# Opening of the attention phase: scaling and transposing the first two token tiles on the tensor engine, with a re-ordered opening schedule

A Trainium2 kernel in Tile, reviewed for correctness before it was run.

## The reference

~~~python
import numpy as np
import jax
import jax.numpy as jnp
def _softmax(x, axis=-1):
    return jax.nn.softmax(x, axis=axis)
def _gelu(x):
    return jax.nn.gelu(x, approximate=True)
def _silu(x):
    return jax.nn.silu(x)
def _sigmoid(x):
    return jax.nn.sigmoid(x)
def _layernorm(x, axis=-1, eps=1e-05):
    m = jnp.mean(x, axis=axis, keepdims=True)
    v = jnp.var(x, axis=axis, keepdims=True)
    return (x - m) / jnp.sqrt(v + eps)
def _scatter_add(tgt, idx, src, axis=0):
    return tgt.at[idx].add(src)
def _segment_sum(src, seg, n):
    return jax.ops.segment_sum(src, seg, n)
kernel_name = 'mk_adaln_d1_jaxref_r2_e56152'
def setup_inputs(seed: int=0):
    np.random.seed(seed)
    _w = jnp.asarray
    def _L0_attn_setup():
        import jax, jax.numpy as jnp
        import numpy as np
        EPS = 1e-12
        key = jax.random.key(seed)
        k1, k2 = jax.random.split(key)
        b, n, d = (4, 2048, 512)
        x = jax.random.normal(k1, (b, n, d), dtype=jnp.float32)
        W_qkva = jax.random.normal(k2, (3 * d, d), dtype=jnp.float32) * 0.02
        gamma = jnp.ones((d,), dtype=jnp.float32)
        return {'x': x, 'W_qkva': W_qkva, 'gamma': gamma}
    _L0_attn_in = _L0_attn_setup()
    def _L0_ffn_setup():
        import jax, jax.numpy as jnp
        import numpy as np
        BLOCK = 16
        _GRID = jnp.array([0.0, 0.5, 1.0, 1.5, 2.0, 3.0, 4.0, 6.0], dtype=jnp.float32)
        _MID = jnp.array([0.25, 0.75, 1.25, 1.75, 2.5, 3.5, 5.0], dtype=jnp.float32)
        def fp4_quant_dequant(x):
            shape = x.shape
            xb = x.reshape(shape[:-1] + (shape[-1] // BLOCK, BLOCK))
            scale = jnp.max(jnp.abs(xb), axis=-1, keepdims=True) / 6.0
            scale = jnp.maximum(scale, jnp.float32(1e-12))
            xn = xb / scale
            idx = jnp.searchsorted(_MID, jnp.abs(xn))
            q = _GRID[idx] * jnp.sign(xn) * scale
            return q.reshape(shape)
        def fp4_linear(x, w):
            xq = fp4_quant_dequant(x)
            wq = fp4_quant_dequant(w)
            return jnp.einsum('bsk,nk->bsn', xq, wq)
        key = jax.random.key(seed)
        k1, k2, k3, k4 = jax.random.split(key, 4)
        H, I = (512, 1408)
        x = jax.random.normal(k1, (4, 2048, H), dtype=jnp.float32)
        w_gate = jax.random.normal(k2, (I, H), dtype=jnp.float32) * 0.02
        w_up = jax.random.normal(k3, (I, H), dtype=jnp.float32) * 0.02
        w_down = jax.random.normal(k4, (H, I), dtype=jnp.float32) * 0.02
        return {'x': x, 'w_gate': w_gate, 'w_up': w_up, 'w_down': w_down}
    _L0_ffn_in = _L0_ffn_setup()
    _L0_c = _w((lambda *s: np.random.randn(*s).astype(np.float32) * 0.05)(2, 512))
    _L0_wmod = _w((lambda *s: np.random.randn(*s).astype(np.float32) * 0.05)(512, 6 * 512) * 512 ** (-0.5))
    _d = {'L0_attn_x': _L0_attn_in['x'], 'L0_attn_W_qkva': _L0_attn_in['W_qkva'], 'L0_attn_gamma': _L0_attn_in['gamma'], 'L0_ffn_w_gate': _L0_ffn_in['w_gate'], 'L0_ffn_w_up': _L0_ffn_in['w_up'], 'L0_ffn_w_down': _L0_ffn_in['w_down'], 'L0_c': _L0_c, 'L0_wmod': _L0_wmod}
    _x0 = _d['L0_attn_x']
    _d['L0_attn_x'] = jax.random.normal(jax.random.fold_in(jax.random.key(seed), 1), (2, 4096, 512), dtype=_x0.dtype)
    del _x0
    return _d
def reference(L0_attn_x, L0_attn_W_qkva, L0_attn_gamma, L0_ffn_w_gate, L0_ffn_w_up, L0_ffn_w_down, L0_c, L0_wmod):
    def _L0_attn_ref(x, W_qkva, gamma):
        import jax, jax.numpy as jnp
        import numpy as np
        EPS = 1e-12
        d = gamma.shape[0]
        scale = d ** 0.5
        norm = jnp.maximum(jnp.linalg.norm(x, axis=-1, keepdims=True), EPS)
        xn = x / norm * scale * gamma
        h = jnp.einsum('bnd,ed->bne', xn, W_qkva)
        q, kv, a = jnp.split(h, 3, axis=-1)
        a = jax.nn.sigmoid(a)
        def binop(e_i, e_j):
            a_i, kv_i = e_i
            a_j, kv_j = e_j
            return (a_j * a_i, a_j * kv_i + kv_j)
        _, y = jax.lax.associative_scan(binop, (a, kv), axis=1)
        return q * y
    def _L0_ffn_ref(x, w_gate, w_up, w_down):
        import jax, jax.numpy as jnp
        import numpy as np
        BLOCK = 16
        _GRID = jnp.array([0.0, 0.5, 1.0, 1.5, 2.0, 3.0, 4.0, 6.0], dtype=jnp.float32)
        _MID = jnp.array([0.25, 0.75, 1.25, 1.75, 2.5, 3.5, 5.0], dtype=jnp.float32)
        def fp4_quant_dequant(x):
            shape = x.shape
            xb = x.reshape(shape[:-1] + (shape[-1] // BLOCK, BLOCK))
            scale = jnp.max(jnp.abs(xb), axis=-1, keepdims=True) / 6.0
            scale = jnp.maximum(scale, jnp.float32(1e-12))
            xn = xb / scale
            idx = jnp.searchsorted(_MID, jnp.abs(xn))
            q = _GRID[idx] * jnp.sign(xn) * scale
            return q.reshape(shape)
        def fp4_linear(x, w):
            xq = fp4_quant_dequant(x)
            wq = fp4_quant_dequant(w)
            return jnp.einsum('bsk,nk->bsn', xq, wq)
        gate = fp4_linear(x, w_gate)
        y = fp4_linear(x, w_up)
        h = jax.nn.silu(gate) * y
        return fp4_linear(h, w_down)
    x = L0_attn_x
    mod = (_silu(L0_c) @ L0_wmod).reshape(L0_c.shape[0], 6, 1, -1)
    sa, ca, ga, sb, cb, gb = (mod[:, 0], mod[:, 1], mod[:, 2], mod[:, 3], mod[:, 4], mod[:, 5])
    ga = (2 * (ga >= 0) - 1) * jnp.maximum(jnp.abs(ga), 0.25)
    gb = (2 * (gb >= 0) - 1) * jnp.maximum(jnp.abs(gb), 0.25)
    h = _layernorm(x, axis=-1) * (1 + ca) + sa
    x = x + ga * _L0_attn_ref(h, L0_attn_W_qkva, L0_attn_gamma)
    h = _layernorm(x, axis=-1) * (1 + cb) + sb
    x = x + gb * _L0_ffn_ref(h, L0_ffn_w_gate, L0_ffn_w_up, L0_ffn_w_down)
    return x
_drawn_inputs = setup_inputs
def setup_inputs(seed=0):
    import zlib
    import numpy as np
    out = dict(_drawn_inputs(seed))
    spreads = {'L0_attn_gamma': (1.0, 0.6)}
    factors = {'L0_ffn_w_gate': 2.689}
    for name, (base, spread) in spreads.items():
        noise = np.random.default_rng([zlib.crc32(name.encode()), seed]).standard_normal(out[name].shape)
        drawn = base * np.exp(spread * noise) if base else spread * noise
        out[name] = jnp.asarray(drawn.astype(out[name].dtype))
    for name, factor in factors.items():
        out[name] = (out[name] * factor).astype(out[name].dtype)
    return out
~~~

## The kernel before

This version passed the check below.

~~~python
from contextlib import ExitStack
import concourse.bass as bass
import concourse.tile as tile
from concourse import mybir
from concourse._compat import with_exitstack
from concourse.masks import make_identity
F32 = mybir.dt.float32
F16 = mybir.dt.float16
BF16 = mybir.dt.bfloat16
U16 = mybir.dt.uint16
AF = mybir.ActivationFunctionType
ALU = mybir.AluOpType
AX = mybir.AxisListType
PSUM = bass.MemoryType.PSUM
DRAM = bass.MemoryType.DRAM
P = 128
D = 512
KC = D // P
B = 2
N = 4096
INTER = 1408
IC = INTER // P
QB = 16
NBX = D // QB
NBH = INTER // QB
TB = 512
BPB = N // TB
NBLK = B * BPB
NT = B * N // P
CHUNKS = [(0, 512), (512, 1024), (1024, 1408)]
WIDE = [(j, n1 - n0) for j, (n0, n1) in enumerate(CHUNKS)]
TIE = 1.0 + 3.0 * 2.0**-23
UNTIE = 1.0 - 3.0 * 2.0**-23
MAGIC = 2.0**22
FLOOR = 1.25 * MAGIC
WPEAK = 2.0**11
XGAIN = 2.0**8
@with_exitstack
def tile_adaln_block(
    ctx: ExitStack,
    tc: tile.TileContext,
    x: bass.AP,
    w_qkva: bass.AP,
    gamma: bass.AP,
    w_gate: bass.AP,
    w_up: bass.AP,
    w_down: bass.AP,
    c: bass.AP,
    wmod: bass.AP,
    out: bass.AP,
):
    nc = tc.nc
    V, A, G, T, S = nc.vector, nc.scalar, nc.gpsimd, nc.tensor, nc.sync
    const = ctx.enter_context(tc.tile_pool(name="const", bufs=1))
    work = ctx.enter_context(tc.tile_pool(name="work", bufs=2))
    small = ctx.enter_context(tc.tile_pool(name="small", bufs=3))
    dram = ctx.enter_context(tc.tile_pool(name="dram", bufs=1, space=DRAM))
    psm = ctx.enter_context(tc.tile_pool(name="psm", bufs=1, space=PSUM))
    pst = ctx.enter_context(tc.tile_pool(name="pst", bufs=2, space=PSUM))
    modd = [dram.tile([B, D], F32, name=f"modd_{s}") for s in range(6)]
    def ctile(shape, dtype, name, tag=None):
        return const.tile(shape, dtype, name=name, tag=tag or name)
    def bank(j, shape=(P, TB)):
        return psm.tile(list(shape), F32, name="mm", tag=f"mm{j}")
    def side(shape):
        return pst.tile(list(shape), F32, name="sd", tag="sd")
    mhalf = ctile([P, 4], F32, "mhalf")
    V.memset(mhalf, -0.5)
    phalf = ctile([P, 4], F32, "phalf")
    V.memset(phalf, 0.5)
    ugu = ctile([P, 2], F32, "ugu")
    ud = ctile([P, 1], F32, "ud")
    def blocks(ap):
        return ap.rearrange("p (b k) -> p b k", k=QB)
    def spread(ap, nb):
        return ap.unsqueeze(2).to_broadcast([P, nb, QB])
    def flat(ap):
        return ap.rearrange("p a d -> p (a d)")
    ring = None
    def quant(src, sb, rt, nb, hl, late=False):
        inv = small.tile([P, nb], F32, name="inv", tag=f"inv{nb}", bufs=2)
        V.reciprocal(inv, sb)
        sh = small.tile([P, nb], BF16, name="sh", tag=f"sh{nb}", bufs=2)
        A.activation(sh, sb, AF.Copy, scale=rt)
        yield
        pool, w = (ring, INTER) if nb == NBH else (work, D)
        xn = pool.tile([P, w], F32, name="xn", tag=f"xn{w}", bufs=1)[:, : nb * QB]
        V.tensor_tensor(blocks(xn), blocks(src), spread(inv, nb), ALU.mult)
        sl = small.tile([P, nb], F32, name="sl", tag=f"sl{nb}", bufs=2)
        V.scalar_tensor_tensor(
            out=sl, in0=sb, scalar=rt, in1=sh, op0=ALU.mult, op1=ALU.subtract
        )
        she = pool.tile([P, w], BF16, name="she", tag=f"she{w}", bufs=1)[:, : nb * QB]
        if not late:
            A.activation(blocks(she), spread(sh, nb), AF.Copy, scale=WPEAK)
        yield
        a = src
        A.activation(a, xn, AF.Abs, scale=MAGIC)
        if late:
            A.activation(blocks(she), spread(sh, nb), AF.Copy, scale=WPEAK)
        sle = pool.tile([P, w], F16, name="sle", tag=f"sle{w}", bufs=1)[:, : nb * QB]
        A.activation(blocks(sle), spread(sl, nb), AF.Copy, scale=WPEAK)
        yield
        V.scalar_tensor_tensor(out=xn, in0=a, scalar=FLOOR, in1=xn, op0=ALU.max, op1=ALU.add)
        yield
        nq = hl[:, 0, :]
        V.scalar_tensor_tensor(out=nq, in0=a, scalar=FLOOR, in1=xn, op0=ALU.max, op1=ALU.subtract)
        yield
        V.tensor_tensor(hl[:, 1, :], nq, sle, ALU.mult)
        yield
        V.tensor_tensor(nq, nq, she, ALU.mult)
    def run(steps):
        for _ in steps:
            pass
    def act_scales(am, nb, gain, ncol, got):
        sb = small.tile([P, nb], F32, name="sb", tag=f"sb{nb}", bufs=2)
        V.tensor_scalar(sb, am, 6e-12, TIE / 6.0, ALU.max, ALU.mult)
        rms = small.tile([P, 1], F32, name="rms", tag=f"rms{nb}")
        V.tensor_reduce(rms, sb, AX.X, ALU.max)
        rt = small.tile([P, 1], F32, name="rt", tag=f"rt{nb}")
        V.reciprocal(rt, rms)
        u = small.tile([P, ncol], F32, name="u", tag=f"u{nb}", bufs=5)
        A.activation(u, gain, AF.Copy, scale=rms)
        got += [sb, rt, u]
    def block_max(am, src):
        V.tensor_reduce(
            am, src.rearrange("p (b k) -> p b k", k=QB), AX.X, ALU.max, apply_absolute_value=True
        )
    def moments(xt):
        st = small.tile([P, 6], F32, name="st", tag="st", bufs=10)
        V.bn_stats(st, xt)
        return st
    def mean(st):
        mv = small.tile([P, 2], F32, name="mv", tag="mv", bufs=10)
        V.bn_aggr(mv, st)
        return mv
    def deviation(mv):
        rstd = small.tile([P, 1], F32, name="rstd", tag="rstd", bufs=10)
        G.tensor_scalar(rstd, mv[:, 1:2], 1e-5, None, ALU.add)
        G.tensor_tensor(rstd, rstd, mhalf[:, 0:1], ALU.pow)
        return rstd
    def center(xt, mean, scale):
        h = load_tile()
        V.scalar_tensor_tensor(
            out=h, in0=xt, scalar=mean, in1=scale, op0=ALU.subtract, op1=ALU.mult
        )
        return h
    def shift(h, rstd, by):
        V.scalar_tensor_tensor(out=h, in0=h, scalar=rstd, in1=by, op0=ALU.mult, op1=ALU.add)
    def new_hl():
        return work.tile([P, 2, D], F16, name="hl", tag="hl", bufs=4)
    def load_tile():
        return work.tile([P, D], F32, name="ld", tag="ld", bufs=6)
    pa = ExitStack()
    wpool = pa.enter_context(tc.tile_pool(name="wpool", bufs=1))
    apool = pa.enter_context(tc.tile_pool(name="apool", bufs=1))
    def atile(shape, dtype, name, bufs=1):
        return apool.tile(shape, dtype, name=name, tag=name, bufs=bufs)
    scratch = [ctile([P, INTER * KC], F32, f"scratch{j}", tag=f"weights{j}") for j in range(3)]
    def piece(j, n, w):
        return scratch[j][:, n * D : (n + w) * D]
    wm = {}
    for s, (j, n) in {1: (0, 0), 0: (0, KC), 2: (1, 0), 3: (1, KC), 4: (0, 0), 5: (0, KC)}.items():
        wm[s] = piece(j, n, KC).rearrange("p (k e) -> p k e", k=KC)
    def group(e):
        j, n = (2, 3 * e) if e < 3 else (1, 2 * KC)
        return piece(j, n, 3).rearrange("p (k f) -> p k f", k=KC)
    wq = [group(e) for e in range(KC)]
    spare = scratch[2].bitcast(BF16)[:, 18 * D : 22 * D]
    wsq = spare[:, : KC * 3 * P].rearrange("p (k f) -> p k f", k=KC)
    cT = atile([P, KC, B], F32, "cT")
    sc = atile([P, KC, B], F32, "sc")
    gT = atile([P, KC], F32, "gT")
    g2 = atile([P, KC], BF16, "g2")
    A.dma_start(gT, gamma)
    A.dma_start(cT, c)
    id2 = atile([B, B], F32, "id2")
    ident, ones = (scratch[0].bitcast(BF16)[:, 16 * D + n * P :][:, :P] for n in range(2))
    make_identity(nc, ident)
    V.memset(ones, 1.0)
    V.tensor_copy(id2, ident[:B, :B])
    warm = atile([P, 4], F32, "warm")
    A.activation(warm, mhalf, AF.Sigmoid)
    def load_mod(s, k0=0, k1=KC):
        S.dma_start(
            wm[s][:, k0:k1, :],
            wmod[k0 * P : k1 * P, s * D : (s + 1) * D].rearrange("(k p) e -> p k e", p=P),
        )
    def mod_spread(s, b, k, pm):
        T.matmul(
            pm,
            sc[:, k, b : b + 1].to_broadcast([P, P]),
            wm[s][:, k, :],
            start=k == 0 and s != 1,
            stop=k == KC - 1,
        )
    def mod_rows(*mods, pm=None):
        pm = side((P, D)) if pm is None else pm
        rows = [(s, slice(32 * n, 32 * n + B)) for n, s in enumerate(mods)]
        steps = [(k, *r) for k in range(KC) for r in rows]
        for k, s, at in steps:
            T.matmul(
                pm[at, :],
                sc[:, k, :],
                wm[s][:, k, :],
                start=k == 0,
                stop=k == KC - 1,
                tile_position=(0, at.start),
            )
        return pm, rows
    def signed_floor(dst, src, mag):
        A.activation(mag, src, AF.Abs)
        V.tensor_scalar(dst, src, 0.0, 2.0, ALU.is_ge, ALU.mult)
        V.tensor_scalar(mag, mag, 0.25, None, ALU.max)
        V.scalar_tensor_tensor(
            out=dst, in0=dst, scalar=1.0, in1=mag, op0=ALU.subtract, op1=ALU.mult
        )
    def mod_row(row, pm, s, at):
        if s == 5:
            mag = apool.tile([P, D], F32, name="mag", tag="y", bufs=3)
            signed_floor(row[at, :], pm[at, :], mag[at, :])
        else:
            A.activation(row[at, :], pm[at, :], AF.Copy, bias=1.0 if s in (1, 4) else 0.0)
    def mod_send(row, s, at):
        G.dma_start(modd[s], row[at, :])
    def new_row():
        return apool.tile([P, D], F32, name="row", tag="row", bufs=1)
    def mod_store(pm, rows):
        row = new_row()
        for s, at in rows:
            mod_row(row, pm, s, at)
            mod_send(row, s, at)
    def mod_load(s, b, tag):
        t = ctile([P, D], F32, f"mod{s}_{b}", tag=tag)
        S.dma_start(t, modd[s][b : b + 1, :].to_broadcast([P, D]))
        return t
    wqT = [wpool.tile([P, 2, KC, 3, P], F16, name=f"wqT{e}", tag=f"wqT{e}") for e in range(KC)]
    us = atile([P, KC], F32, "us")
    rs = atile([P, KC], F32, "rs")
    gs = atile([P, KC, KC], F32, "gs")
    gq = atile([P, KC, B], F32, "gq")
    def load_qkva(e, h):
        S.dma_start(wq[e][:, 2 * h : 2 * h + 2], w_qkva[e][:, 2 * h : 2 * h + 2])
    def square_gamma():
        A.activation(g2, gT, AF.Square)
    def square_qkva(e, h):
        h = slice(2 * h, 2 * h + 2)
        A.activation(wsq[:, h, :], wq[e][:, h, :], AF.Square)
    def sum_qkva(e, ps):
        for k in range(KC):
            T.matmul(
                ps,
                g2[:, k : k + 1].to_broadcast([P, P]),
                wsq[:, k, :],
                start=k == 0,
                stop=k == KC - 1,
            )
        return ps
    def top_qkva(e, ps):
        V.tensor_reduce(us[:, e : e + 1], ps, AX.X, ALU.max)
    def power_qkva(e):
        u = us[:, e : e + 1]
        G.tensor_scalar(u, u, 1e-36, 2.0**-28 / (XGAIN * XGAIN), ALU.max, ALU.mult)
        G.tensor_tensor(rs[:, e : e + 1], u, mhalf[:, :1], ALU.pow)
    def gain_qkva(e):
        V.reciprocal(us[:, e : e + 1], rs[:, e : e + 1])
    def share_qkva(e):
        G.tensor_scalar(gs[:, e, :], gT, rs[:, e : e + 1], 1.0 / XGAIN, ALU.mult, ALU.mult)
    def hi_qkva(e, k):
        A.activation(
            wqT[e][:, 0, k].rearrange("p a f -> p (a f)"),
            wq[e][:, k, :],
            AF.Copy,
            scale=gs[:, e, k : k + 1],
        )
    def lo_qkva(e, k):
        hi, lo = (wqT[e][:, n, k].rearrange("p a f -> p (a f)") for n in range(2))
        V.scalar_tensor_tensor(
            out=lo,
            in0=wq[e][:, k, :],
            scalar=gs[:, e, k : k + 1],
            in1=hi,
            op0=ALU.mult,
            op1=ALU.subtract,
        )
    PARTS = (2, 1, 0)
    xld, xstat, xh, xrows = {}, {}, {}, {}
    def norm_load(g):
        i, t = divmod(g, KC)
        if i not in xrows:
            xrows[i] = apool.tile([P, KC, D], F32, name="xr", tag="xr", bufs=4)
        xld[g] = xrows[i][:, t, :]
        b, t0 = divmod(g * P, N)
        S.dma_start(xld[g], x[b, t0 : t0 + P, :])
    def norm_moments(g):
        xstat[g] = moments(xld[g])
    def norm_mean(g):
        xstat[g] = [mean(xstat[g])]
    def norm_rstd(g):
        xstat[g].append(deviation(xstat[g][0]))
    def norm_stats(g):
        norm_mean(g)
        norm_rstd(g)
    def norm_center(g, by=None):
        xh[g] = center(xld.pop(g), xstat[g][0][:, 0:1], ca[g * P // N] if by is None else by)
    def norm_shift(g, by=None):
        shift(xh[g], xstat.pop(g)[1], sa[g * P // N] if by is None else by)
    def norm_square(g):
        h = xh[g]
        sq = work.tile([P, D], BF16, name="sq", tag="sq", bufs=1)
        ss = small.tile([P, 1], F32, name="ss", tag="ss", bufs=8)
        A.activation(sq, h, AF.Square, accum_out=ss)
        xh[g] = h, ss
    def norm_gain(g, engine=V):
        h, ss = xh[g]
        engine.tensor_scalar(ss, ss, 1e-24, 1.0 / (D * XGAIN * XGAIN), ALU.max, ALU.mult)
        rn = small.tile([P, 1], F32, name="rn", tag="rn", bufs=8)
        G.tensor_tensor(rn, ss, mhalf[:, 0:1], ALU.pow)
        xh[g] = h, rn
    def norm_hi(g):
        h, rn = xh[g]
        hl = new_hl()
        A.activation(hl[:, 0, :], h, AF.Copy, scale=rn)
        xh[g] = h, rn, hl
    def norm_low(g):
        h, rn, hl = xh[g]
        V.scalar_tensor_tensor(
            out=hl[:, 1, :], in0=h, scalar=rn, in1=hl[:, 0, :], op0=ALU.mult, op1=ALU.subtract
        )
    def norm_turn(g, xT):
        t = g % KC
        S.dma_start_transpose(xT[:, :, t * P : (t + 1) * P], flat(xh.pop(g)[2]))
    def norm_lo(g, xT):
        norm_low(g)
        norm_turn(g, xT)
    def new_xT():
        return apool.tile([P, 2 * KC, TB], F16, name="xT", tag="xT", bufs=2)
    carry = [None] * KC
    PASSES = [(0, 0), (0, 1), (1, 0)]
    FIRST = [slice(0, TB // 2), slice(TB // 2, TB)]
    def mix(i, xT, e, got):
        ps = [bank(3 * (e % 2) + j) for j in range(3)]
        got.append((i, e, ps))
        for t in FIRST if i == 0 and e == 0 else [slice(0, TB)]:
            for pp, part in zip(ps, PARTS):
                n = 0
                for k in range(KC):
                    for wp, xp in PASSES:
                        T.matmul(
                            pp[:, t],
                            wqT[e][:, wp, k, part, :],
                            xT[:, xp * KC + k, t],
                            start=n == 0,
                            stop=n == 3 * KC - 1,
                        )
                        n += 1
                yield
    def gates(i, e, ps):
        sig = apool.tile([P, TB], F32, name="sig", tag="sig", bufs=1)
        A.activation(sig, ps[0], AF.Sigmoid, scale=us[:, e : e + 1])
        return i, e, ps, sig
    def scan(i, e, ps, sig):
        y = apool.tile([P, TB], F32, name="y", tag="y", bufs=3)
        init = 0.0 if i % BPB == 0 else carry[e]
        V.tensor_tensor_scan(out=y, data0=sig, data1=ps[1], initial=init, op0=ALU.mult, op1=ALU.add)
        return i, e, ps, y
    def carry_on(i, e, ps, y):
        if i % BPB != BPB - 1:
            cy = small.tile([P, 1], F32, name="cy", tag="cy", bufs=8)
            A.copy(cy, y[:, TB - 1 : TB])
            carry[e] = cy
    def read_out(i, e, ps, y):
        b = i // BPB
        V.scalar_tensor_tensor(
            out=y, in0=ps[2], scalar=gq[:, e, b : b + 1], in1=y, op0=ALU.mult, op1=ALU.mult
        )
        return i, e, y
    def halves(i, e, y):
        yh = apool.tile([P, 2, TB], U16, name="yh", tag="yh", bufs=1)
        A.copy(yh, y.bitcast(U16).rearrange("p (t h) -> p h t", h=2))
        return i, e, y, yh
    def turned(i, e, y, yh):
        yt = apool.tile([P, 2, KC, P], U16, name="yt", tag="yt", bufs=2)
        S.dma_start_transpose(
            yt.rearrange("p h t e -> p (h t) e"), yh.rearrange("p h t -> p (h t)")
        )
        return i, e, y, yt
    def joined(i, e, y, yt):
        A.copy(
            y.bitcast(U16).rearrange("p (t e h) -> p t e h", t=KC, h=2),
            yt.rearrange("p h t e -> p t e h"),
        )
        return i, e, y
    def residual(i, e, y):
        xs = xrows[i][:, :, e * P : (e + 1) * P]
        G.tensor_tensor(xs, xs, y.rearrange("p (t e) -> p t e", t=KC), ALU.add)
        return i, e, xs
    def store(i, e, xs):
        b, t0 = divmod(i * TB, N)
        G.dma_start(
            out[b, t0 : t0 + TB, e * P : (e + 1) * P].rearrange("(t p) d -> p t d", p=P), xs
        )
    am_g = [atile([P, NBX], F32, f"amg_{i}") for i in range(IC)]
    am_u = [atile([P, NBX], F32, f"amu_{i}") for i in range(IC)]
    am_d = [[atile([P, w // QB], F32, f"amd_{i}_{j}") for j, w in WIDE] for i in range(KC)]
    gsum = atile([P, 3], F32, "gsum")
    rwk = atile([P, 3], F32, "rwk")
    def load_rows(w, i):
        wt = load_tile()
        S.dma_start(wt, w[i * P : (i + 1) * P, :])
        return wt
    def load_down(i, j):
        n0, n1 = CHUNKS[j]
        wt = load_tile()[:, : n1 - n0]
        S.dma_start(wt, w_down[i * P : (i + 1) * P, n0:n1])
        return wt
    def weight_max(wt, am, col, first):
        block_max(am, wt)
        V.tensor_scalar(am, am, 6e-12, TIE / 6.0, ALU.max, ALU.mult)
        if first:
            V.tensor_reduce(gsum[:, col : col + 1], am, AX.X, ALU.max)
        else:
            m = small.tile([P, 1], F32, name="gm", tag="gm")
            V.tensor_reduce(m, am, AX.X, ALU.max)
            V.tensor_tensor(gsum[:, col : col + 1], gsum[:, col : col + 1], m, ALU.max)
    gmax = dram.tile([P, 3], F32, name="gmax")
    peaks = []
    def collect_max():
        G.dma_start(gmax, gsum)
    def spread_max():
        gall = apool.tile([P, P, 3], F32, name="gall", tag="row", bufs=1)
        G.dma_start(gall, gmax.unsqueeze(0).to_broadcast([P, P, 3]))
        peaks.append(gall)
    def finish_max():
        gs = small.tile([P, 3], F32, name="gs", tag="gs", bufs=1)
        V.tensor_reduce(gs, peaks.pop().rearrange("p q c -> p c q"), AX.X, ALU.max)
        V.reciprocal(rwk, gs)
        un = UNTIE * UNTIE / (WPEAK * WPEAK)
        V.tensor_scalar(ugu, gs[:, 0:2], un, None, ALU.mult)
        V.tensor_scalar(ud, gs[:, 2:3], un, None, ALU.mult)
    wts = {}
    def weights(name, j, shape):
        if name not in wts:
            wts[name] = ctile(shape, F16, name, tag=f"weights{j}")
        return wts[name]
    def quant_rows(wt, i, am, col):
        dst = weights(("wgT", "wuT")[col], col, [P, 2 * KC, INTER])
        hl = new_hl()
        yield from quant(wt, am, rwk[:, col : col + 1], NBX, hl, late=True)
        S.dma_start_transpose(dst[:, :, i * P : (i + 1) * P], flat(hl))
    def wd_chunk(wp, k):
        j = k * P // 512
        n0, n1 = CHUNKS[j]
        return 2 * (n0 // P) + wp * ((n1 - n0) // P) + k - n0 // P
    def quant_down(wt, i, j):
        n0, n1 = CHUNKS[j]
        w = n1 - n0
        dst = weights("wdT", 2, [P, 2 * IC, D])
        hl = new_hl().rearrange("p a d -> p (a d)")[:, : 2 * w]
        yield from quant(
            wt,
            am_d[i][j],
            rwk[:, 2:3],
            w // QB,
            hl.rearrange("p (a d) -> p a d", a=2),
            late=True,
        )
        c = wd_chunk(0, n0 // P)
        S.dma_start_transpose(dst[:, c : c + 2 * w // P, i * P : (i + 1) * P], hl)
    plan = []
    rows = [(i, col, w, ams) for i in range(IC) for col, w, ams in ((0, w_gate, am_g), (1, w_up, am_u))]
    for n in range(0, len(rows), 2):
        plan.append([("max", r) for r in rows[n : n + 2]])
    downs = [(i, j) for i in range(KC) for j, _ in WIDE]
    for n in range(0, len(downs), 2):
        plan.append([("maxd", r) for r in downs[n : n + 2]])
    plan.append([("collect", None)])
    plan.append([("spread", None)])
    plan.append([("finish", None)])
    for n, r in enumerate(rows):
        plan.append([("rows", r)])
    for r in downs:
        plan.append([("down", r)])
    def load_units(items):
        got = []
        for kind, arg in items:
            if kind in ("max", "rows"):
                got.append((kind, arg, load_rows(arg[2], arg[0])))
            elif kind in ("maxd", "down"):
                got.append((kind, arg, load_down(*arg)))
            else:
                got.append((kind, arg, None))
        return got
    def prep_gain(e):
        u = us[:, e : e + 1]
        G.tensor_scalar(gq[:, e, :], gq[:, e, :], u, u, ALU.mult, ALU.mult)
    qx, x1s, xst, gbs = {}, {}, {}, {}
    mods = {}
    def mods_for(b):
        if b not in mods:
            mods[b] = (mod_load(4, b, f"mod_c{b}"), mod_load(3, b, f"mod_s{b}"))
        return mods[b]
    def load_x1(i):
        x1 = load_tile()
        b, t0 = divmod(i * P, N)
        S.dma_start(x1, out[b, t0 : t0 + P, :])
        return x1
    def stats_x(x1):
        sq = work.tile([P, D], BF16, name="sq", tag="sq", bufs=1)
        nm = small.tile([P, 1], F32, name="nm", tag="nm", bufs=5)
        A.activation(sq, x1, AF.Copy, scale=-1.0 / D, accum_out=nm)
        sq = work.tile([P, D], BF16, name="sq", tag="sq", bufs=1)
        ss = small.tile([P, 1], F32, name="vs", tag="vs")
        A.activation(sq, x1, AF.Square, bias=nm, accum_out=ss)
        rstd = small.tile([P, 1], F32, name="rstd", tag="rstd", bufs=10)
        G.tensor_scalar(rstd, ss, 1.0 / D, 1e-5, ALU.mult, ALU.add)
        G.tensor_tensor(rstd, rstd, mhalf[:, 0:1], ALU.pow)
        return nm, rstd
    def quant_x(i, x1, st):
        scale, by = mods_for(i * P // N)
        nm, rstd = st
        h = x1
        V.scalar_tensor_tensor(out=h, in0=h, scalar=nm, in1=scale, op0=ALU.add, op1=ALU.mult)
        yield
        shift(h, rstd, by)
        yield
        am = small.tile([P, NBX], F32, name="amx", tag="amx")
        block_max(am, h)
        yield
        got = []
        act_scales(am, NBX, ugu, 2, got)
        sb, rt, u = got
        hl = new_hl()
        yield from quant(h, sb, rt, NBX, hl)
        x2T = work.tile([P, 2 * KC, P], F16, name="x2T", tag="x2T", bufs=3)
        S.dma_start_transpose(x2T, flat(hl))
        qx[i] = x2T, u
    class Unit:
        def __init__(self, kind, arg, wt):
            self.kind, self.arg, self.wt = kind, arg, wt
            self.step = 0
            if kind == "rows":
                i, col, _, ams = arg
                self.gen = quant_rows(wt, i, ams[i], col)
            elif kind == "down":
                self.gen = quant_down(wt, *arg)
        def advance(self, pos):
            if self.kind in ("rows", "down"):
                if pos == self.step:
                    next(self.gen, None)
                    self.step += 1
            elif pos == 3:
                if self.kind == "max":
                    i, col, _, ams = self.arg
                    weight_max(self.wt, ams[i], col, i == 0)
                elif self.kind == "maxd":
                    i, j = self.arg
                    weight_max(self.wt, am_d[i][j], 2, self.arg == (0, 0))
                elif self.kind == "collect":
                    collect_max()
                elif self.kind == "spread":
                    spread_max()
                else:
                    finish_max()
                self.step = 7
    ca = [ctile([P, D], F32, "ca0", tag="mod_c0"), None]
    sa = [ctile([P, D], F32, "sa0", tag="mod_s0"), None]
    OPENING = """
    warm0 wl0_1 wl0_0 xl_1 wm1_0 xl_0 xl_3 gg sq0_1 wm1_1 wm1_2 sq0_0 wm1_3 wm0_0 mo_1 sg
    wm0_1 sum0 warm1 xl_2 mu ag_1 ms1_0 cl0 wm0_2 wm0_3 mo_0 pw0 wl1_0 ag_0 xl_5 mo_3 gs0
    wm2_3 ms1_1 rs_1 hi0_0 rc0 wm2_2 ag_3 hi0_1 lo0_0 ms1_2 wm2_0 rs_0 hi0_2 wm2_1 lo0_1 ms1_3
    wl1_1 hi0_3 rs_3 lo0_2 xl_7 lo0_3 ms0_0 wl2_1 ca wl2_0 ce_1 ms0_1 mo_2 ms0_2 ag_2 ce_3
    rs_2 ms0_3 warm2 ce_0 sq1_0 sh_0 sh_1 xq_0 sh_3 xq_1 xg_0 ce_2 xq_3 xg_1 mo_5 xh_0 rows
    ag_5 xg_3 sh_2 xh_1 rs_5 xq_2 xo_0 sq1_1 xo_1 xt_0 xg_2 mo_7 xh_3 xt_1 ag_7 sum1 warm3
    rst2 xh_2 xo_3 rs_7 cl1 xt_3 rst1 xo_2 pw1 rst0 ce_5 xt_2 rdm1 sa rtr warm4 mm0_0 ce_7 gs1
    sq2_1 rdm0 wl3_1 xl_6 xl_4 wl3_0 xl_8 xl_9 xl_10 rc1 sh_7 sq2_0 sh_5 hi1_3 sum2 gqa lo1_3
    hi1_0 gqf mm0_1 lo1_0 hi1_2 xq_7 cl2 lo1_2 pw2 hi1_1 xq_5 rc2 pg_1 lo1_1 gs2 pg_0 mo_6
    mm1_0 hi2_2 xg_7 hi2_3 ag_6 lo2_2 pg_2 hi2_1 xg_5 lo2_3 ga_0 lo2_1 sq3_1 rs_6 sn_0 sq3_0
    mo_4 cy_0 sum3 hi2_0 ag_4 ro_0 rs_4 mm1_1 ga_1 cl3 yh_0 lo2_0 pw3 ce_6 xh_7 yt_0 gs3 ce_4
    xh_5 mm1_2 rc3 hi3_2 sh_6 pg_3 hi3_3 sh_4 hi3_1 xo_7 hi3_0 mm2_0 xq_6 lo3_2 xt_7 lo3_3
    xq_4 xg_6 lo3_1 jo_0 lo3_0 xg_4 mm2_1 xo_5 re_0 sn_1 xt_5 od_0 cy_1 ga_2 mm2_2 xh_6 xo_6
    ro_1 xt_6 yh_1 mm3_0 xh_4 yt_1 xo_4 sn_2 xt_4 mm3_1 cy_2 ro_2 ga_3 mo_8 yh_2 mm3_2 ag_8
    ce_8 rs_8 yt_2 sh_8 mo_9 xq_8 ag_9 rs_9 xg_8
    """
    def opening(xT, nxT):
        pm, sums, slots, turns = {}, {}, {}, {}
        gqc = atile([P, KC, B], F32, "gqc")
        mag = atile([P, KC, B], F32, "mag")
        def spread(s, k):
            if k == 0:
                pm[s] = side((P, D))
                if s == 1:
                    T.matmul(
                        pm[s],
                        ones[:1, :],
                        ones[:1, :1].to_broadcast([1, D]),
                        start=True,
                        stop=False,
                    )
            mod_spread(s, 0, k, pm[s])
        def all_rows():
            pm["rows"], at = mod_rows(2, 1, 0, pm=bank(1))
            pm["at"] = dict(at)
            pm["row"] = new_row()
        def columns():
            pm["cols"] = side((P, KC, B))
            for k in range(KC):
                T.matmul(
                    pm["cols"][:, k, :],
                    pm["row"][pm["at"][2], k * P : (k + 1) * P],
                    id2,
                    start=True,
                    stop=True,
                )
        def gate_size():
            A.activation(mag, pm["cols"], AF.Abs)
            A.copy(gqc, pm["cols"])
        def gate_floor():
            G.tensor_scalar(gq, gqc, 0.0, 2.0, ALU.is_ge, ALU.mult)
            G.tensor_scalar(mag, mag, 0.25, None, ALU.max)
            G.tensor_scalar(gq, gq, 1.0, None, ALU.subtract)
            G.tensor_tensor(gq, gq, mag, ALU.mult)
        def warm_up(n):
            pp = bank(2)
            for _ in range(n):
                T.matmul(pp[:, :P], ones, ones, start=True, stop=True)
        def sum_group(e):
            sums[e] = sum_qkva(e, (bank(3) if e < 2 else side((P, TB)))[:, : 3 * P])
        def products(s, q):
            if q == 0:
                slots[s] = []
                turns[s] = mix(0, xT, s, slots[s])
            step(turns[s], 1 if s else 3)
        def on(fn):
            def go(s):
                slots[s] = fn(*slots[s])
            return go
        def gate(s):
            slots[s] = gates(*slots[s][0])
        steps = dict(
            sg=lambda: A.activation(sc, cT, AF.Sigmoid),
            mu=lambda: V.tensor_mul(sc, sc, cT),
            xl=norm_load,
            wl=load_qkva,
            wm=lambda s, k: load_mod(s, k, k + 1),
            ms=spread,
            ca=lambda: A.copy(ca[0], pm[1]),
            sa=lambda: A.copy(sa[0], pm[0]),
            rows=all_rows,
            rst=lambda s: mod_row(pm["row"], pm["rows"], s, pm["at"][s]),
            rdm=lambda s: mod_send(pm["row"], s, pm["at"][s]),
            rtr=columns,
            gqa=gate_size,
            gqf=gate_floor,
            warm=lambda n: warm_up((48, 10, 36, 14, 20)[n]),
            sq=square_qkva,
            gg=square_gamma,
            sum=sum_group,
            cl=lambda e: top_qkva(e, sums[e]),
            pw=power_qkva,
            gs=share_qkva,
            hi=hi_qkva,
            lo=lo_qkva,
            rc=gain_qkva,
            mo=norm_moments,
            ag=norm_mean,
            rs=norm_rstd,
            ce=lambda g: norm_center(g, pm[1] if g < KC else None),
            sh=lambda g: norm_shift(g, pm[0] if g < KC else None),
            xq=norm_square,
            xg=lambda g: norm_gain(g, G),
            xh=norm_hi,
            xo=norm_low,
            xt=lambda g: norm_turn(g, xT if g < KC else nxT),
            mm=products,
            ga=gate,
            sn=on(scan),
            cy=lambda s: carry_on(*slots[s]),
            pg=prep_gain,
            ro=on(read_out),
            yh=on(halves),
            yt=on(turned),
            jo=on(joined),
            re=on(residual),
            od=lambda s: store(*slots[s]),
        )
        for name in OPENING.split():
            word = name.rstrip("0123456789_")
            steps[word](*(int(n) for n in name[len(word) :].split("_") if n))
        return slots[KC - 1], [slots[1], slots[2]]
    def step(gen, n=1):
        for _ in range(n):
            if gen is not None:
                next(gen, None)
    units, coming = [], []
    rows = None
    NS = NBLK * KC
    MODS = 22
    QUARTERS = [slot for slot in range(5, 21) if slot % KC != 2]
    plan = [[]] * (KC + 1) + plan
    order = tc.manual_schedule(engines={V.engine, A.engine, G.engine, S.engine, T.engine})
    with order:
        xT, nxT = new_xT(), new_xT()
        gate, joining = opening(xT, nxT)
        for slot in range(KC, NS + 3):
            i, e = divmod(slot, KC)
            if e == 0 and slot < NS:
                xT = nxT
                nxT = new_xT() if i + 1 < NBLK else None
            units, coming = coming, load_units(plan[slot]) if slot < len(plan) else []
            g = slot + KC
            if g + 3 < NT:
                norm_load(g + 3)
            cur = None
            if slot < NS:
                got = []
                step(mix(i, xT, e, got), 3)
                cur = got[0]
            late = rows
            rows = mod_rows(3, 4, 5) if slot == MODS else None
            if len(joining) == 2 or slot >= NS + 2:
                store(*residual(*joined(*joining.pop(0))))
            if g < NT:
                norm_hi(g)
            if gate is not None:
                gate = scan(*gate)
                carry_on(*gate)
            if g + 2 < NT:
                norm_moments(g + 2)
            if gate is not None:
                gate = read_out(*gate)
            if g < NT:
                norm_lo(g, nxT)
            if gate is not None:
                joining.append(turned(*halves(*gate)))
            if g + 2 < NT:
                norm_stats(g + 2)
            for u in units:
                u.advance(1)
            if g + 1 < NT:
                norm_center(g + 1)
            for u in units:
                u.advance(2)
                u.advance(3)
            if cur is not None:
                cur = gates(*cur)
            if g + 1 < NT:
                norm_shift(g + 1)
                norm_square(g + 1)
            for u in units:
                u.advance(4)
            coming = [Unit(*c_) for c_ in coming]
            for u in coming:
                u.advance(0)
            if g + 1 < NT:
                norm_gain(g + 1, G)
            for u in units:
                u.advance(5)
                u.advance(6)
            assert all(u.step == 7 for u in units)
            if slot in QUARTERS:
                m, k = divmod(QUARTERS.index(slot), KC)
                load_mod(3 + m, k, k + 1)
            if late is not None:
                mod_store(*late)
            if slot == KC + 1:
                ca[1] = mod_load(1, 1, "mod_c1")
                sa[1] = mod_load(0, 1, "mod_s1")
            if slot == NS // 2 + KC:
                mods_for(0)
            if slot == NS // 2 + 2 * KC:
                gbs[0] = mod_load(5, 0, "mod_gb")
            if slot in (NS - 6, NS - 5):
                for n in range(2):
                    n += 2 * (slot - NS + 6)
                    x1s[n] = load_x1(n)
            if NS - 5 <= slot < NS - 1:
                n = slot - NS + 5
                xst[n] = stats_x(x1s[n])
                if n in (1, 2):
                    run(quant_x(n - 1, x1s.pop(n - 1), xst.pop(n - 1)))
            gate = cur
    tc.no_sync_barrier()
    wgT, wuT, wdT = wts["wgT"], wts["wuT"], wts["wdT"]
    pa.close()
    gring = ctx.enter_context(tc.tile_pool(name="gring", bufs=2))
    ring = ctx.enter_context(tc.tile_pool(name="ring", bufs=2))
    def products(i):
        x2T, u = qx.pop(i)
        pairs = []
        for j, (n0, n1) in enumerate(CHUNKS):
            pair = []
            for m, wt in enumerate((wgT, wuT)):
                pp = bank(2 * j + m)
                n = 0
                for k in range(KC):
                    for xp, wp in PASSES:
                        T.matmul(
                            pp[:, : n1 - n0],
                            x2T[:, xp * KC + k, :],
                            wt[:, wp * KC + k, n0:n1],
                            start=n == 0,
                            stop=n == 3 * KC - 1,
                        )
                        n += 1
                pair.append(pp)
            pairs.append(pair)
        return pairs, u, gring.tile([P, INTER], F32, name="hid", tag="hid", bufs=2)
    def silu(j, pairs, u, hid):
        w = CHUNKS[j][1] - CHUNKS[j][0]
        sl = gring.tile([P, 512], F32, name="silu", tag="silu")
        A.activation(sl[:, :w], pairs[j][0][:, :w], AF.Silu, scale=u[:, 0:1])
        return sl
    def gated(j, sl, pairs, u, hid):
        n0, n1 = CHUNKS[j]
        V.scalar_tensor_tensor(
            out=hid[:, n0:n1],
            in0=pairs[j][1][:, : n1 - n0],
            scalar=u[:, 1:2],
            in1=sl[:, : n1 - n0],
            op0=ALU.mult,
            op1=ALU.mult,
        )
    def quant_h(i, hid):
        am = small.tile([P, NBH], F32, name="amh", tag="amh")
        block_max(am, hid)
        got = []
        act_scales(am, NBH, ud, 1, got)
        sb, rt, u = got
        hl = ring.tile([P, 2, INTER], F16, name="hhl", tag="hhl", bufs=2)
        yield from quant(hid, sb, rt, NBH, hl)
        hT = ring.tile([P, 2 * IC, P], F16, name="hT", tag="hT", bufs=3)
        S.dma_start_transpose(hT, flat(hl))
        qh[i] = hT, u
    def down_part(hT, pd, d):
        n = 0
        for k in range(IC):
            for hp, wp in PASSES:
                T.matmul(
                    pd,
                    hT[:, hp * IC + k, :],
                    wdT[:, wd_chunk(wp, k), d],
                    start=n == 0,
                    stop=n == 3 * IC - 1,
                )
                n += 1
    def down(i):
        hT, u = qh.pop(i)
        pd = side((P, D))
        down_part(hT, pd, slice(0, D))
        return i, pd, u
    def last_down(i):
        hT, u = qh.pop(i)
        b, t0 = divmod(i * P, N)
        o = new_out()
        for n in range(2):
            d = slice(n * D // 2, (n + 1) * D // 2)
            pd = bank(n)[:, : D // 2]
            down_part(hT, pd, d)
            scaled(o[:, d], pd, u, gbs[b][:, d])
            V.tensor_tensor(o[:, d], o[:, d], last_x1[:, d], ALU.add)
            S.dma_start(out[b, t0 : t0 + P, d], o[:, d])
    def new_out():
        return ring.tile([P, D], F32, name="o", tag="o", bufs=3)
    def scaled(o, pd, u, by):
        V.scalar_tensor_tensor(out=o, in0=pd, scalar=u, in1=by, op0=ALU.mult, op1=ALU.mult)
    def finish(i, pd, u):
        b, t0 = divmod(i * P, N)
        if b not in gbs:
            t = ring.tile([P, D], F32, name="mod_gb1", tag="mod_gb1", bufs=1)
            S.dma_start(t, modd[5][b : b + 1, :].to_broadcast([P, D]))
            gbs[b] = t
        o = new_out()
        scaled(o, pd, u, gbs[b])
        G.dma_start(out[b, t0 : t0 + P, :], o, accum_op=ALU.add)
    LAG, LEAD = 2, 2
    qh = {}
    with tc.manual_schedule(engines={V.engine, A.engine, G.engine, S.engine, T.engine}):
        h = None
        ended = []
        for i in range(NT):
            last = i == NT - 1
            work_i = products(i)
            downs = [] if i == NT - 2 else [i - LAG - 1, i - LAG] if last else [i - LAG]
            ending, ended = ended, [down(d) for d in downs if d >= 0]
            x = None
            if i + LEAD < NT:
                x = quant_x(i + LEAD, x1s.pop(i + LEAD), xst.pop(i + LEAD))
            if i + LEAD + 2 < NT:
                x1s[i + LEAD + 2] = load_x1(i + LEAD + 2)
            step(x, 2)
            step(h)
            step(h)
            step(h, 2)
            sl = silu(0, *work_i)
            step(x)
            if i + LEAD + 1 < NT and i > 0:
                xst[i + LEAD + 1] = stats_x(x1s[i + LEAD + 1])
            step(x)
            gated(0, sl, *work_i)
            step(x)
            sl = silu(1, *work_i)
            step(x)
            for e in ending:
                finish(*e)
            step(x, 4)
            gated(1, sl, *work_i)
            gated(2, silu(2, *work_i), *work_i)
            h = quant_h(i, work_i[2])
            step(h, 3)
        step(h, 2)
        last_x1 = load_x1(NT - 1)
        finish(*ended.pop(0))
        step(h, 3)
        ended.append(down(NT - 2))
        finish(*ended.pop(0))
        for e in ended:
            finish(*e)
        last_down(NT - 1)
_TC = dict(schedule_with_timeline_sim=True)
_INS = [
    "L0_attn_x",
    "L0_attn_W_qkva",
    "L0_attn_gamma",
    "L0_ffn_w_gate",
    "L0_ffn_w_up",
    "L0_ffn_w_down",
    "L0_c",
    "L0_wmod",
]
_OUTS = [((B, N, D), "float32")]
def kernel(**inputs):
    import numpy as _np
    import concourse.bacc as _bacc
    import concourse.tile as _tile
    from concourse import mybir as _mybir
    from concourse.bass_utils import run_bass_kernel_spmd as _run
    nc = _bacc.Bacc("TRN2", target_bir_lowering=False, num_devices=1)
    arrays, args = {}, []
    for name in _INS:
        a = _np.asarray(inputs[name])
        if name == "L0_c":
            a = a.reshape(B, KC, P).transpose(2, 1, 0)
        if name == "L0_attn_gamma":
            a = a.reshape(KC, P).T
        if name == "L0_attn_W_qkva":
            a = a.reshape(3, KC, P, KC, P).transpose(1, 4, 3, 0, 2).reshape(KC, P, KC, 3 * P)
        a = _np.ascontiguousarray(a)
        arrays[f"in_{name}_dram"] = a
        args.append(
            nc.dram_tensor(
                f"in_{name}_dram", a.shape, _mybir.dt.from_np(a.dtype), kind="ExternalInput"
            ).ap()
        )
    for i, (shape, dtype) in enumerate(_OUTS):
        dt = _mybir.dt.from_np(_np.dtype(dtype))
        args.append(nc.dram_tensor(f"out_{i}_dram", shape, dt, kind="ExternalOutput").ap())
    with _tile.TileContext(nc, **_TC) as tc:
        tile_adaln_block(tc, *args)
    r = _run(nc, [arrays], core_ids=[0])
    got = tuple(r.results[0][f"out_{i}_dram"] for i in range(len(_OUTS)))
    return got[0]
~~~

## The change

The first two token tiles reach the first projection sooner if they skip the DMA transpose. For each, GpSimd scales the identity by the row's norm gain, and four fp32 matmuls against that diagonal scale and transpose the normalised tile in one go into a PSUM bank. ScalarE copies the result to the fp16 high half of `xT` and VectorE subtracts to form the low half. The modulation rows move to bank 5, two warm-up bursts go and a third shrinks, and the opening order is rewritten around the shorter path.

~~~diff
--- before.py
+++ after.py
@@ -329,8 +329,23 @@
         )
     def norm_turn(g, xT):
         t = g % KC
         S.dma_start_transpose(xT[:, :, t * P : (t + 1) * P], flat(xh.pop(g)[2]))
+    def norm_diag(g):
+        h, rn = xh[g]
+        dg = small.tile([P, P], F32, name="dg", tag="dg", bufs=2)
+        G.tensor_scalar(dg, ident, rn, None, ALU.mult)
+        xh[g] = h, dg
+    def diag_turn(g, pp):
+        h, dg = xh[g]
+        for k in range(KC):
+            T.matmul(pp[:, k * P : (k + 1) * P], h[:, k * P : (k + 1) * P], dg, start=True, stop=True)
+        xh[g] = pp.rearrange("p (k t) -> p k t", k=KC)
+    def diag_hi(g, xT):
+        A.copy(xT[:, :KC, g * P : (g + 1) * P], xh[g])
+    def diag_low(g, xT):
+        cols = slice(g * P, (g + 1) * P)
+        V.tensor_tensor(xT[:, KC:, cols], xh.pop(g), xT[:, :KC, cols], ALU.subtract)
     def norm_lo(g, xT):
         norm_low(g)
         norm_turn(g, xT)
     def new_xT():
@@ -565,23 +580,23 @@
                 self.step = 7
     ca = [ctile([P, D], F32, "ca0", tag="mod_c0"), None]
     sa = [ctile([P, D], F32, "sa0", tag="mod_s0"), None]
     OPENING = """
-    warm0 wl0_1 wl0_0 xl_1 wm1_0 xl_0 xl_3 gg sq0_1 wm1_1 wm1_2 sq0_0 wm1_3 wm0_0 mo_1 sg
-    wm0_1 sum0 warm1 xl_2 mu ag_1 ms1_0 cl0 wm0_2 wm0_3 mo_0 pw0 wl1_0 ag_0 xl_5 mo_3 gs0
-    wm2_3 ms1_1 rs_1 hi0_0 rc0 wm2_2 ag_3 hi0_1 lo0_0 ms1_2 wm2_0 rs_0 hi0_2 wm2_1 lo0_1 ms1_3
-    wl1_1 hi0_3 rs_3 lo0_2 xl_7 lo0_3 ms0_0 wl2_1 ca wl2_0 ce_1 ms0_1 mo_2 ms0_2 ag_2 ce_3
-    rs_2 ms0_3 warm2 ce_0 sq1_0 sh_0 sh_1 xq_0 sh_3 xq_1 xg_0 ce_2 xq_3 xg_1 mo_5 xh_0 rows
-    ag_5 xg_3 sh_2 xh_1 rs_5 xq_2 xo_0 sq1_1 xo_1 xt_0 xg_2 mo_7 xh_3 xt_1 ag_7 sum1 warm3
-    rst2 xh_2 xo_3 rs_7 cl1 xt_3 rst1 xo_2 pw1 rst0 ce_5 xt_2 rdm1 sa rtr warm4 mm0_0 ce_7 gs1
-    sq2_1 rdm0 wl3_1 xl_6 xl_4 wl3_0 xl_8 xl_9 xl_10 rc1 sh_7 sq2_0 sh_5 hi1_3 sum2 gqa lo1_3
-    hi1_0 gqf mm0_1 lo1_0 hi1_2 xq_7 cl2 lo1_2 pw2 hi1_1 xq_5 rc2 pg_1 lo1_1 gs2 pg_0 mo_6
-    mm1_0 hi2_2 xg_7 hi2_3 ag_6 lo2_2 pg_2 hi2_1 xg_5 lo2_3 ga_0 lo2_1 sq3_1 rs_6 sn_0 sq3_0
-    mo_4 cy_0 sum3 hi2_0 ag_4 ro_0 rs_4 mm1_1 ga_1 cl3 yh_0 lo2_0 pw3 ce_6 xh_7 yt_0 gs3 ce_4
-    xh_5 mm1_2 rc3 hi3_2 sh_6 pg_3 hi3_3 sh_4 hi3_1 xo_7 hi3_0 mm2_0 xq_6 lo3_2 xt_7 lo3_3
-    xq_4 xg_6 lo3_1 jo_0 lo3_0 xg_4 mm2_1 xo_5 re_0 sn_1 xt_5 od_0 cy_1 ga_2 mm2_2 xh_6 xo_6
-    ro_1 xt_6 yh_1 mm3_0 xh_4 yt_1 xo_4 sn_2 xt_4 mm3_1 cy_2 ro_2 ga_3 mo_8 yh_2 mm3_2 ag_8
-    ce_8 rs_8 yt_2 sh_8 mo_9 xq_8 ag_9 rs_9 xg_8
+    warm0 wl0_1 wl0_0 xl_1 wm1_0 xl_0 gg xl_3 sq0_1 wm1_1 wm1_2 mo_1 sq0_0 wm1_3 wm0_0 sum0 sg
+    mu wm0_1 ag_1 warm1 cl0 xl_2 wm0_2 mo_0 pw0 wm0_3 ms1_0 ag_0 mo_3 wm2_3 gs0 hi0_0 rs_1
+    wm2_2 ms1_1 rc0 ag_3 hi0_1 wm2_0 lo0_0 rs_0 wm2_1 ms1_2 hi0_2 lo0_1 wl1_0 hi0_3 lo0_2 rs_3
+    xl_5 ms1_3 wl1_1 lo0_3 xl_7 ms0_0 ca ce_1 wl2_1 wl2_0 ms0_1 mo_2 ag_2 ce_3 rs_2 ms0_2 ce_0
+    ms0_3 warm2 sh_0 xq_0 sh_1 rows sh_3 xq_1 xg_0 ce_2 xq_3 xd_0 xg_1 sh_2 sq1_0 mo_5 xd_1
+    sq1_1 xg_3 ag_5 mo_7 xt_0 xq_2 ag_7 rs_5 ce_5 sum1 xh_0 xg_2 rst2 xt_1 cl1 xh_3 xo_0 pw1
+    ce_7 rtr xh_1 gs1 rs_7 xh_2 xo_1 mm0_0 xo_3 sa hi1_3 xt_3 xo_2 hi1_0 rc1 sh_7 sq2_1 xt_2
+    sh_5 sq2_0 lo1_3 wl3_1 rst1 xl_6 lo1_0 sum2 xl_4 rst0 rdm1 wl3_0 mm0_1 cl2 gqa rdm0 hi1_2
+    xl_8 xl_9 gqf xq_7 lo1_2 xl_10 hi1_1 pw2 xq_5 rc2 pg_1 lo1_1 gs2 hi2_2 pg_0 mo_6 xg_7
+    hi2_3 mm1_0 ag_6 lo2_2 hi2_1 pg_2 xg_5 lo2_3 ga_0 lo2_1 sq3_1 rs_6 sn_0 sq3_0 mo_4 sum3
+    cy_0 hi2_0 ag_4 mm1_1 ro_0 rs_4 ga_1 yh_0 cl3 lo2_0 pw3 yt_0 xh_7 ce_6 gs3 xh_5 ce_4 mm1_2
+    hi3_2 rc3 sh_6 pg_3 hi3_3 sh_4 hi3_1 xo_7 hi3_0 mm2_0 xq_6 xt_7 lo3_2 lo3_3 xq_4 xg_6
+    lo3_1 jo_0 xg_4 lo3_0 mm2_1 xo_5 re_0 xt_5 sn_1 od_0 cy_1 ga_2 mm2_2 xh_6 xo_6 xt_6 ro_1
+    mm3_0 yh_1 yt_1 xh_4 xo_4 xt_4 sn_2 mm3_1 cy_2 ga_3 ro_2 yh_2 mo_8 mm3_2 ag_8 ce_8 rs_8
+    yt_2 sh_8 xq_8 mo_9 ag_9 rs_9 xg_8
     """
     def opening(xT, nxT):
         pm, sums, slots, turns = {}, {}, {}, {}
         gqc = atile([P, KC, B], F32, "gqc")
@@ -598,9 +613,9 @@
                         stop=False,
                     )
             mod_spread(s, 0, k, pm[s])
         def all_rows():
-            pm["rows"], at = mod_rows(2, 1, 0, pm=bank(1))
+            pm["rows"], at = mod_rows(2, 1, 0, pm=bank(5))
             pm["at"] = dict(at)
             pm["row"] = new_row()
         def columns():
             pm["cols"] = side((P, KC, B))
@@ -651,9 +666,9 @@
             rdm=lambda s: mod_send(pm["row"], s, pm["at"][s]),
             rtr=columns,
             gqa=gate_size,
             gqf=gate_floor,
-            warm=lambda n: warm_up((48, 10, 36, 14, 20)[n]),
+            warm=lambda n: warm_up((48, 10, 8)[n]),
             sq=square_qkva,
             gg=square_gamma,
             sum=sum_group,
             cl=lambda e: top_qkva(e, sums[e]),
@@ -668,11 +683,12 @@
             ce=lambda g: norm_center(g, pm[1] if g < KC else None),
             sh=lambda g: norm_shift(g, pm[0] if g < KC else None),
             xq=norm_square,
             xg=lambda g: norm_gain(g, G),
-            xh=norm_hi,
-            xo=norm_low,
-            xt=lambda g: norm_turn(g, xT if g < KC else nxT),
+            xd=norm_diag,
+            xh=lambda g: norm_hi(g) if g > 1 else diag_hi(g, xT),
+            xo=lambda g: norm_low(g) if g > 1 else diag_low(g, xT),
+            xt=lambda g: norm_turn(g, xT if g < KC else nxT) if g > 1 else diag_turn(g, bank(4 - 2 * g)),
             mm=products,
             ga=gate,
             sn=on(scan),
             cy=lambda s: carry_on(*slots[s]),
~~~

## The check

The check is the build for the chip, then a run in the instruction-level simulator with its race detector on. The run must end, and the outputs must be finite and agree with the reference within bounds. The ways it can end:

A. it passes
B. a data race: two accesses to the same memory (SBUF, PSUM or DRAM) that nothing orders, a PSUM bank conflict among them
C. a semaphore race: a wait that different increments can meet, or an increment or clear that is not ordered with a wait and can change what the wait sees
D. deadlock or hang: instructions wait on each other for ever, whether the build finds the cycle, the simulator stops, or the run times out
E. NaN or inf turns up in an output or on the way
F. wrong values: finite, but they differ from the reference by more than the check allows
G. a read of memory that was never written or still holds another tile's data, or an access out of bounds
H. the build refuses the kernel: no space, an operand or instruction that the hardware rules do not allow, or a check of the builder such as low-precision accumulation
I. the chip stops the program with an error

## The review, before the run

**Layout and arithmetic.** `diag_turn` computes `h_k.T @ dg`, so `pp[f, k*P+t] = h[t, k*P+f] * rn[t]`. This is the layout `dma_start_transpose` left in `xT[:, k, t]`: high chunks at 0..3, low at 4..7. Both operands are F32, as in `mod_spread`. Each matmul writes 128 columns of one bank and nothing accumulates. `diag_low` has one PSUM and one SBUF input. Safe.

**`ident`.** It sits at bf16 columns 8192..8319 of `scratch[0]`. The `wm` pieces there end at 8192, so it is intact when `xd_0` and `xd_1` read it.

**PSUM banks.**
- Bank 4: `xt_0`, then `xh_0` and `xo_0`, all before `mm1_0`.
- Bank 2: `warm2`, `xt_1`, `xh_1`, `xo_1`, then `mm0_0`.
- Bank 5: `rows`, then `rst2`, `rst1`, `rst0`, then `mm1_0`.
- Bank 3: `sum1` and `cl1` before `mm1_0`.
- The ScalarE and VectorE reads of one `pp` are ordered, because `diag_low` reads the `xT` half that `diag_hi` writes.

**Side slots (two).** `rtr` takes a third tile before `sa`, but the last readers of `pm[1]` (`ca`, `ce_2`) come earlier. `sum2` follows `sa`. No cycle.

**Order of tokens.** For every tile the chain load, moments, mean, center, shift, square, gain holds, with rstd before shift. `ce_7` precedes `rs_7` but needs only the mean, and `sh_7` follows both `rs_7` and `sa`. `mm0_0` reads only columns 0..255, which are tiles 0 and 1. `xt_2` and `xt_3` precede `mm0_1`. `wsq` is rewritten only after the preceding `sum`.

**Other slots.** The six `ld` slots suffice: `ce_6` is the seventh, after `xt_1`. `hl` is used less than before, and two `dg` slots serve two tiles. The traced order is a valid serial order, so the in-order queues do not lock.

**SBUF space.** The change adds `dg`, `[P, P]` F32 with `bufs=2`, in `small`: 1024 B per partition for the whole kernel. Nothing is taken away. Signs of a full memory abound: `ident`, `ones` and `wsq` are squeezed into spare `scratch` columns, and `mag` and `gall` borrow other tags. Per-partition sums, tiles rounded up to 32 B:
- `const`: 3×22528 + 5×2048 + 128 = 77952.
- `work`: hl 8192, ld 12288, sq 1024, xn 2048, she 1024, sle 1024, x2T 6144 = 31744.
- `small` before: inv 1152, sh 640, sl 1152, sb 960, rms and rt 384, u 320, st/mv/rstd 960, ss/rn/cy 768, amx 384, amh 1056, the rest 384 = 8160.
- `wpool`: 4×6144 = 24576.
- `apool`: xr 32768, xT 16384, y 6144, yt 4096, row/sig/yh 6144, block maxima 4224, small tiles 480 = 70240.

All five pools are open together until `pa.close()`. The total before is 212672. The Trainium skill's SBUF page gives 224 KiB less 16 KiB of DMA scratch, or 212992, so the old version fitted with 320 B to spare. With `dg` the total is 213696, about 704 B over. The FFN phase, near 182 kB, is not the problem.

One doubt remains. If padding were smaller, or tags used only after `pa.close()` (such as `amh` and `inv88`) were not counted during the first phase, `dg` would fit. A pool's slots are sized over all tiles of a tag, which argues for one fixed reservation. The elaborately tuned opening suggests an author who had built something close to this, which argues for a pass.

**Numerics.** Each output is one fp32 product plus exact zeros, and the fp16 high/low split keeps the old precision. No NaN source, because `h` is fully written.

Least trusted place: `dg = small.tile([P, P], F32, name="dg", tag="dg", bufs=2)`.

A 0.34, B 0.02, C 0.01, D 0.03, E 0.01, F 0.02, G 0.01, H 0.55, I 0.01

Forecast: H.

## The result

The version was refused by the build.

~~~text
ValueError: Not enough space for pool "apool" with 68.59375 kb per partition, max_allocated=0 in MemoryType.SB. There was 67.75 kb per partition left
  Pool allocated at kernel.py:156
  line 975, in kernel: tile_adaln_block(tc, *args)
~~~

## The repair

A later version passed the same check. Against the failing version:

~~~diff
--- before.py
+++ after.py
@@ -168,6 +168,7 @@
     wq = [group(e) for e in range(KC)]
     spare = scratch[2].bitcast(BF16)[:, 18 * D : 22 * D]
     wsq = spare[:, : KC * 3 * P].rearrange("p (k f) -> p k f", k=KC)
+    diag = spare[:, KC * 3 * P :].bitcast(F32)
     cT = atile([P, KC, B], F32, "cT")
     sc = atile([P, KC, B], F32, "sc")
     gT = atile([P, KC], F32, "gT")
@@ -332,7 +333,7 @@
         S.dma_start_transpose(xT[:, :, t * P : (t + 1) * P], flat(xh.pop(g)[2]))
     def norm_diag(g):
         h, rn = xh[g]
-        dg = small.tile([P, P], F32, name="dg", tag="dg", bufs=2)
+        dg = diag[:, g * P : (g + 1) * P]
         G.tensor_scalar(dg, ident, rn, None, ALU.mult)
         xh[g] = h, dg
     def diag_turn(g, pp):
~~~

## Which parts matter

Each of these was run through the same check:

- only the part of the repair at lines 171 to 171 (from `cT = atile([P, KC, B], F32, "cT")`) of the failing version: was refused by the build, as before

## Why

**The fault.** The line that costs the build is `dg = small.tile([P, P], F32, name="dg", tag="dg", bufs=2)` in `norm_diag`. A `[P, P]` F32 tile takes 128 × 4 = 512 bytes per partition, and `bufs=2` makes that 1024. The pool `small` is opened on `ctx` and stays open for the whole kernel, so these bytes are reserved even though only the `xd` and `xt` steps of the first two tiles use them.

**Why the message names `apool`.** The pools `const`, `work` and `small` are opened first, followed by `wpool` and `apool` on `pa`. `apool` is the last SBUF pool of the attention phase, so growth in the others that they can still hold, but that leaves less than `apool` needs, shows up as too little room for `apool`. The change adds no tile to `apool`.

**The arithmetic.** Read as units of 1024 bytes, the wanted 68.59375 kb is 70240 bytes. That is exactly what the tags of `apool` add up to: `xr` 32768, `xT` 16384, `y` 6144, `yt` 4096, `row`, `sig` and `yh` together 6144, the block maxima 4224 and the small tiles 480.

The 67.75 kb left is 69376 bytes, so the shortfall is 864 bytes. Without the 1024 bytes of `dg`, 70400 bytes would be left. `apool` would then fit with 160 to spare, which agrees with the earlier version passing. One buffer instead of two would still leave only 69888 bytes and be refused (not run).

**The repair.** The cure is `dg = diag[:, g * P : (g + 1) * P]`, which takes the tile out of `small`. The other line, `diag = spare[:, KC * 3 * P :].bitcast(F32)`, only supplies the storage. Run alone it was refused as before, because the allocation in `small` was still there. The `dg` line alone was not run; by the code it would name an undefined `diag`.

The storage was already paid for and idle:
- `spare` is bf16 columns 9216 to 11263 of `scratch[2]`, which is 2048 elements.
- The three `wq` groups held there end at 9 × 512 F32, which is bf16 column 9216.
- `wsq` takes the first `KC * 3 * P` = 1536 elements of `spare`.
- The remaining 512 bf16 elements are 1024 bytes, or 256 F32 columns.

That holds exactly two `[P, P]` tiles, one each for `g` = 0 and `g` = 1. Those are the only tiles that take the diagonal path, so the two never share a column.

This cures the fault and does not silence a check: the kernel's reservation returns to its earlier size and the data has a place of its own.

**What has nothing to do with it.** The move of the modulation rows to `bank(5)`, the banks chosen by `bank(4 - 2 * g)`, the shorter warm-up and the rewritten `OPENING` all stand in the repaired version, which passed.

**What is not settled.** A count of the tags in `const`, `work`, `small` and `wpool`, with `dg`, gives 143456 bytes. If the builder's budget is 212992 bytes, the message implies 143616. The 160 bytes between them are not explained: the budget may be smaller, or something outside the counted tiles may be reserved.

## On a chip

No program is built, so nothing reaches the chip. The limit behind the refusal is near the memory's size less a reservation, not the size itself: the Trainium skill's page "SBUF — State Buffer" gives 224 KiB per partition, about 208 KiB of it usable after the DMA-descriptor scratch. What a kernel placed 864 bytes past the builder's limit would do is not shown.

## The review in hindsight

The review named the cause and the letter. The deciding step was adding up every SBUF pool open together until `pa.close()`, instead of stopping once the banks and the schedule had proved sound. Its 70240 bytes for `apool` are exactly the 68.59375 kb of the message.

Two figures were slightly off. It predicted "fitted with 320 B to spare" and "about 704 B over". The message gives 864 bytes over, hence 160 to spare before. The review took 212992 bytes as the builder's exact budget, and the page it rests on writes "≈208 KiB". The forecast survived because 1024 added bytes exceed either margin.

It also left open whether tags used only after `pa.close()` count in the first phase. `small` is opened on `ctx`, and the reported remainder lies within 160 bytes of a count that includes them all, so a full reservation fits the figures.

## What to carry to other kernels

When a change adds a tile to a long-lived pool, add up all SBUF pools open at the same time, as tag size × `bufs`, and compare the total with the per-partition budget the Trainium skill gives in "SBUF — State Buffer". Treat a margin of a few hundred bytes as unknown. The builder names the pool that no longer fits, here the last SBUF pool opened for the attention phase, which need not be the one that grew. For a scratch tile needed only briefly, look for an idle part of a buffer already reserved; count out the spans of its other views, and check what else uses those bytes while the tile is live.
